# A change to a kernel

A Trainium2 kernel in raw Bass. Each change is traced through the code before it is run; then its result is given, and at the end why.

## The inputs

From the reference program:

~~~python
kernel_name = 'mk_xattn_ffn_d2_seqx_r8_412e62'
~~~

The reference program's inputs, by name, type and shape:

~~~text
x: float32 [8, 128, 256]
ctx_2048: float32 [8, 128, 256]
L0_xattn_encoding: float32 [2, 1, 1, 256, 8]
L0_xattn_Wq: float32 [128, 128]
L0_xattn_bq: float32 [128]
L0_xattn_Wk: float32 [128, 128]
L0_xattn_bk: float32 [128]
L0_xattn_Wv: float32 [128, 128]
L0_xattn_bv: float32 [128]
L0_xattn_Wm: float32 [128, 128]
L0_xattn_bm: float32 [128]
L0_ffn_router_weight: float32 [16, 256]
L0_ffn_e_bias: float32 [16]
L0_ffn_w_up: float32 [16, 256, 128]
L0_ffn_w_down: float32 [16, 128, 256]
L0_ffn_shared_up: float32 [256, 512]
L0_ffn_shared_down: float32 [512, 256]
L1_xattn_Wq: float32 [256, 256]
L1_xattn_Wk: float32 [256, 256]
L1_xattn_Wv: float32 [256, 256]
L1_ffn_W: float32 [256, 256]
L1_ffn_bias: float32 [256]
L1_ffn_rw1: float32 [64, 256]
L1_ffn_rb1: float32 [64]
L1_ffn_rw2: float32 [32, 64]
L1_ffn_rb2: float32 [32]
L1_ffn_A: float32 [16, 16, 256]
L1_ffn_B: float32 [16, 256, 16]
L1_ffn_gates: float32 [16]
~~~

## The kernel

This version passes the check below. Parts that the changes do not touch are left out, as marked.

~~~python
import itertools
import math
from contextlib import ExitStack
import numpy as np
import concourse.bass as bass
from concourse import mybir
F32 = mybir.dt.float32
BF16 = mybir.dt.bfloat16
I32 = mybir.dt.int32
ALU = mybir.AluOpType
ACT = mybir.ActivationFunctionType
AX_X = mybir.AxisListType.X
P = 128
NB = 8
# ... lines 15 to 18 left out
SCALE = HD ** -0.5
TERMS = 6
ROWS = 64
# ... lines 22 to 27 left out
INTER = 128
SHARED = 512
NCH = NE + SHARED // INTER
TOK = NB * P
HALF = TOK // 2
RH = 64
# ... lines 34 to 47 left out
    def then(self, ins):
        self.n += 1
        ins.then_inc(self.sem, 1)
        self.eng.wait_ge(self.sem, self.base + self.n)
# ... lines 52 to 56 left out
def build(nc, t, out):
    with ExitStack() as ctx:
# ... lines 59 to 111 left out
        before = sb("before", [P, P], BF16)
# ... lines 113 to 152 left out
        nrb1 = sb("nrb1", [2 * RH, 2])
        eh = sb("eh", [2 * RH, HALF // 2])
# ... lines 155 to 168 left out
        misc_free = sem("misc_free")
# ... lines 170 to 279 left out
        def tile_w(n, t_):
            at = 2 * (n % 2) + t_
            return f32_of(qstk[0])[:, at * D:(at + 1) * D]
# ... lines 283 to 291 left out
        def gather_buf(b, k):
            at = (2 * b + k) * D + (2 * b + k >= NB) * (NCH - NE) * INTER
            return wup.rearrange("p f e i -> p (f e i)")[:, at:at + D]
# ... lines 295 to 339 left out
            if isinstance(b, int):
                return start + sum(count(uses, steps, flags, x) for x in range(b))
            per = count(uses, steps, flags, 1)
            return start + count(uses, steps, flags, 0) - per + per * b
        CHUNK = NCH // 4
        FFN_IN = 16 * (2 * 4 + 2)
        B_EARLY = 6
        N_SHARED = NCH - NE
        SHARED_OF = ((0, 4), (4, 2), (6, 2))
        B_END = A_END
        C_PRO = [("v", 0), ("xT", 0), ("q", 0), ("xT", 1), ("q", 1), ("qT", 0), ("qT", 1)]
        C_GONE = [("v", 0), ("xT", 0), ("xT", 1), ("q", 0), ("qT", 0), ("q", 1), ("qT", 1)]
        C_BANK = {("v", 0): 4, ("xT", 0): 5, ("q", 0): 6, ("xT", 1): 0, ("q", 1): 1, ("qT", 0): 2, ("qT", 1): 2}
        def pro_bank(kind, b):
            return psum[:, C_BANK[kind, b], :]
        def pro_full(kind, b):
            return B_END + C_PRO.index((kind, b)) + 1
        def pro_gone(kind, b):
            return B_END + C_GONE.index((kind, b)) + 1
# ... lines 359 to 365 stand in the diff
                u += {1: [("xT", 2)], 3: [("q", 2)], 4: [("v", 1)], 6: [("qT", 2)]}.get(spot, [])
            u += [("qT", b + 2)] if spot == 3 and 0 < b < NB - 2 else []
            u += [("o", b - 1)] if spot == 4 and b else []
# ... lines 369 to 375 stand in the diff
        def bank_of(*use):
            return misc(C_FIRST + USES.index(use))
        def by_act(use):
            return use[0] in ("dxT", "wide", "v", "xT") and use != ("v", 1)
        def gone_v(*use):
            assert not by_act(use)
            return C_FIRST + len([x for x in USES[:USES.index(use) + 1] if not by_act(x)])
        def gone_a(*use):
            assert by_act(use)
            return len([x for x in USES[:USES.index(use) + 1] if by_act(x)])
        def wait_gone(engine, use):
            if by_act(use):
                engine.wait_ge(x_copied, gone_a(*use))
            else:
                engine.wait_ge(misc_free, gone_v(*use))
        def d_xn(b):
            return sq[:, (b % 2) * D:(b % 2 + 1) * D] if b % 4 >= 2 else xn[b % 2][:]
        N_RAW = 3
        def raw(b):
            return prob[2][:, b * 2 * D:(b + 1) * 2 * D] if b < 2 else f32_of(qstk[2])[:, 0:2 * D]
        def wide_bank(b):
            return bank_of("wide", 7) if b == 7 else psum[:, b - N_RAW, :]
# ... lines 398 to 406 stand in the diff
        def y_banks(c):
            return psum[:, 2:4, :] if c == 0 else psum[:, 7:8, :]
        def shared_rows(c):
            first, n = SHARED_OF[c]
            return slice(first * P, (first + n) * P)
        def shared_width(c):
            return SHARED_OF[c][1] * P
        def stack_rows(par, ten, half):
            return scr[par, ten].rearrange("(k r) n -> r k n", r=P)[:, 4 * half:4 * half + 4, :]
        def parts_count(b):
            return 96 * (b // SETS + 1) + 16 * (b % SETS == 0)
        def ones_of(eng, par):
            halves = vt[par][:].rearrange("m a (g t j) r -> m (a g) t j r", g=2, t=2)
            eng.memset(halves[:, :, 0, :, 24:25], 1.0)
            eng.memset(halves[:, :, 1, :, 17:18], 1.0).then_inc(pv_free, 1)
        def add_factors(eng):
            eng.tensor_tensor(qk[:], rope_ab[:, 0], rope_ab[:, 1], ALU.add).then_inc(qk_ready, 1)
        def take_rest(eng, par):
            eng.tensor_tensor(qk_rest[:], qk[:], parts[par][:, :, 0, :], ALU.subtract).then_inc(rest_done, 1)
        def take_third(eng, par, tens=slice(0, 2)):
# ... lines 427 to 430 left out
        def _(sp):
# ... lines 432 to 481 left out
            def max_rows(b, half, ready):
                sp.wait_ge(misc_free, ready)
                sp.dma_start(qstk[b % SETS][MAX_ROW:MAX_ROW + 41:8, 4 * half:4 * half + 4, :],
                             mT[:, half, :]).then_inc(mrow_in[half], 16)
            def rows_at(b, half):
                max_rows(b, half, A_AT["maxT", b, half] + 1)
            sp.wait_ge(fill_out, 16 * 2 * SETS)
            first_to_dram()
            sp.wait_ge(parts_out[0], parts_count(0))
            for half in range(2):
                sp.dma_start(qstk[0][:, 4 * half:4 * half + 4, :], stack_rows(0, 0, half)).then_inc(stack_in[0][half], 16)
            parts_to_dram(1)
            for half in range(2):
                stack_from_dram(1, half)
            max_rows(0, 0, PRO_AT["maxT", 0, 0] + 1)
            parts_to_dram(2)
            rows_at(0, 1)
            for half in range(2):
# ... lines 500 to 507 stand in the diff
                rows_at(6, half)
            for dst, name in ((wr, "wr"), (rows, "rows")):
                sp.dma_start(dst[:], t[name]).then_inc(ffn_in, 16)
            for half in range(2):
                rows_at(7, half)
            for dst, name in ((wc[:], "wc"), (wd[:], "wd"), (wb[:], "wb"), (w1[:], "w1"), (w2[:], "w2"),
                              (nrb1[:, 0:1], "rb1")):
                sp.dma_start(dst, t[name]).then_inc(w2_in, 16)
            def keys_c_to_dram(b):
                src = k_parts(b // 2)[:, b % 2]
                rows_c = key_scr[b].rearrange("(c t) n -> c t n", t=8)
                for first, n in ((0, 3), (3, 2), (5, 3)):
                    sp.dma_start(rows_c[:, first:first + n, :], src[:, 0:n, :]).then_inc(k_out, 16)
            def keys_c_from_dram(b):
                if b >= SETS:
                    sp.wait_ge(st_full, NB * PAIRS + (b - SETS) * C_STEPS + 4)
                for half in range(2):
                    sp.dma_start(kstk[b % SETS][:, 4 * half:4 * half + 4, :],
# ... lines 526 to 580 left out
        def _(pe):
# ... lines 582 to 592 left out
            def max_scores(par, pair, banks):
                for nb in range(2):
                    for s in range(2):
                        rows = slice(ROWS * s, ROWS * s + ROWS)
# ... lines 597 to 606 left out
            def scores(b, k, first=False):
# ... lines 608 to 611 left out
                for mb in range(2):
                    for s in range(2):
                        rows = slice(ROWS * s, ROWS * s + ROWS)
# ... lines 615 to 633 left out
            def turn_x(b):
                pe.wait_ge(xn_ready, NB + b + 1)
                if b < 2:
                    pe.wait_ge(misc_free, A_END)
# ... lines 638 to 646 left out
            for use in PROLOGUE[1:]:
                kind, b = use[0:2]
                u = PRO_AT[use]
                if u + banks_of(use) > 3:
                    pe.wait_ge(misc_free, u - 3 + banks_of(use))
# ... lines 652 to 668 left out
            def a_use(use, bank, u):
                kind, b = use[0:2]
                pe.wait_ge(misc_free, u - 3 + banks_of(use))
# ... lines 672 to 805 left out
            experts = []
            for n in range(2 * N_SHARED):
                down(n // N_SHARED, n % N_SHARED)
                if n + 2 < 2 * N_SHARED:
                    up((n + 2) // N_SHARED, (n + 2) % N_SHARED)
                if n in (3, 4):
                    pe.wait_ge(owner_ready, 1)
                    experts.extend(counted(mybir.EngineType.PE, 16 * (n - 3), min(16 * (n - 2), TILES)))
            def products_wide(b, bank):
                pe.wait_ge(x_copied, gone_a("dxT", b))
                for f in range(2):
                    last = nc.tensor.matmul(bank, xnT[:, f, b * P:(b + 1) * P], wd[:, f, :], start=(f == 0), stop=(f == 1))
                return last
            def d_use(kind, n, bank):
                if kind == "dxT":
                    pe.wait_ge(xn_ready, 3 * NB + n + 1)
                    transposes([d_xn(n)[:, f * P:(f + 1) * P] for f in range(2)], bank)
                elif kind == "wide":
                    products_wide(n, bank).then_inc(misc_full, 1)
# ... lines 825 to 837 stand in the diff
                    last.then_inc(misc_full, 1)
            def wait_bank(use):
                i = USES.index(use)
                if i < 2:
                    pe.wait_ge(misc_free, C_FIRST + i - 1)
                else:
                    wait_gone(pe, USES[i - 2])
            def c_use(kind, b, bank):
                if kind == "xT":
                    pe.wait_ge(xn_ready, 2 * NB + b + 1)
                    transposes([xn[b % 2][:, f * P:(f + 1) * P] for f in range(2)], bank)
                elif kind == "q":
                    if b < 2:
                        pe.wait_ge(misc_free, pro_gone("xT", b))
                    else:
                        wait_gone(pe, ("xT", b))
                    for f in range(2):
                        last = nc.tensor.matmul(bank[:, 0:D], xT1[:, f, :], wc[:, f, 0:D], start=(f == 0), stop=(f == 1))
                    last.then_inc(misc_full, 1)
# ... lines 857 to 866 left out
            def scores_c(b, k):
# ... lines 868 to 874 left out
                if b == 0 and k < 2:
                    pe.wait_ge(stacked_a, k + 1)
                    pe.wait_ge(misc_free, pro_gone("q", 1) if k == 0 else pro_gone("qT", 1))
                if b == 0 and k % 2:
                    pe.wait_ge(stacked_v, k // 2 + 1)
                for pp in range(2):
                    for ch in range(2):
                        for s in range(2):
                            at, rows = 2 * pp + ch, slice(ROWS * s, ROWS * s + ROWS)
                            last = nc.tensor.matmul(exp_buf(k)[:, s, at * P:(at + 1) * P],
# ... lines 885 to 888 left out
            def pv_c(b, par, k):
# ... lines 890 to 893 left out
                for pp in range(2):
                    for j in range(4):
                        h = 4 * pp + j
                        at = 4 * (j % 2) + 2 * pp + j // 2
                        g = 2 * (k % 2) + pp
                        last = nc.tensor.matmul(pv_bank(k // 2)[32 * j:32 * j + 32, g * P:(g + 1) * P],
                                                v[:, 8 * k + h, 8:40], prob[k % 2][:, at * P:(at + 1) * P],
# ... lines 901 to 952 left out
            def place_queries(part, made):
                pe.wait_ge(made, NB + 1)
                for g, kp in itertools.product(range(4), range(2)):
                    rows = slice(32 * g, 32 * g + 32)
# ... lines 957 to 970 left out
            pe.wait_ge(misc_free, pro_gone("q", 0))
# ... lines 972 to 978 left out
            pe.wait_ge(misc_free, pro_gone("q", 1))
# ... lines 980 to 982 left out
            def ring(*use):
                wait_bank(use)
                (d_use if use[0] in ("dxT", "wide", "dh", "dlg") else c_use)(*use, bank_of(*use))
            for b in range(NB):
                for spot in range(2 * C_STEPS):
# ... lines 988 to 992 left out
                    elif b + 1 < NB:
                        scores_c(b + 1, 0)
                    for use in c_uses(b, spot):
                        ring(*use)
            def wide(b):
                products_wide(b, wide_bank(b)).then_inc(wide_done, 1)
            def flip_wxa(b):
                if b >= 2:
                    pe.wait_ge(wt_done, b - 1)
                    pe.wait_ge(result, min(b - 1, N_RAW))
                pe.wait_ge(wxa_done, b + 1)
                for f in range(2):
                    last = nc.tensor.transpose(psum[:, 6 + b % 2, f * P:(f + 1) * P], wxa[b % 4][:, f * P:(f + 1) * P],
                                               eye[:])
                last.then_inc(wt_full, 1)
            def delta(b):
                pe.wait_ge(wt_done, b + 1)
                for f in range(2):
# ... lines 1011 to 1038 stand in the diff
                    flip_wxa(b + 1)
                delta(b)
        @block.scalar
        def _(act):
            def exps(b, k):
                act.wait_ge(st_full, b * PAIRS + k + 1)
                nc.scalar.activation(prob[(b * PAIRS + k) % 3][:], exp_buf(k).rearrange("p a n -> p (a n)"), ACT.Exp,
                                     scale=SCALE).then_inc(exp_done, 1)
            def first_parts(b):
                act.wait_ge(qk_ready, b + 2)
                if b >= 2:
                    act.wait_ge(parts_out[(b - 2) % SETS], parts_count(b - 2))
                nc.scalar.copy(parts[b % 2][:, :, 0, :], qk[:]).then_inc(hi_done, 1)
            def second_parts(b):
                act.wait_ge(rest_done, b + 1)
                nc.scalar.copy(parts[b % 2][:, :, 1, :], qk_rest[:]).then_inc(mid_done, 1)
            def take_values(b):
                u = A_AT["v+wm", b - 1]
                act.wait_ge(misc_full, u + 1)
# ... lines 1058 to 1068 left out
            def up_weights(first):
                e = slice(first, first + CHUNK)
                act.dma_start(wup[:, :, e, :], t["wup"][:, :, e, :]).then_inc(ffn_in, 16)
            def down_weights(first):
                e = slice(first, first + CHUNK)
# ... lines 1074 to 1111 left out
            nc.scalar.activation(sc[:], sc[:], ACT.Exp, scale=-1.0).then_inc(sig_ready, 1)
# ... lines 1113 to 1145 left out
            for n in range(TILE_PAIRS):
                if n + 1 < TILE_PAIRS:
                    take_weights(n + 1)
                wide = len(tiles_of(n)) * P
                act.wait_ge(u_full, n + 1)
                nc.scalar.activation(rel[n % 2][:, 0:wide], psum[:, n % 2, 0:wide], ACT.Relu).then_inc(r_done, 1)
                act.wait_ge(r_done, n + 1)
                nc.scalar.activation(act2[n % 2][:, 0:wide], rel[n % 2][:, 0:wide], ACT.Square).then_inc(s_done, 1)
# ... lines 1154 to 1165 left out
            def guess_roots(b):
                act.wait_ge(ss_ready, b + 1)
                nc.scalar.activation(log_s[:], ss[b % 2][:], ACT.Ln, bias=eps_v[:, b:b + 1], scale=1.0
                                     ).then_inc(log_done, 1)
                act.wait_ge(log_done, 2 * b + 1)
                nc.scalar.activation(guess[b % 2][:, 0, :], log_s[:], ACT.Exp, bias=lead[:], scale=-0.5
# ... lines 1172 to 1181 left out
            def second_parts_c(gone, par):
                act.wait_ge(misc_free, gone)
                nc.scalar.copy(parts[par][:, 0, 1, :], qk_rest[:, 0, :]).then_inc(mid_done, 1)
            def take_xT_c(b):
                act.wait_ge(misc_full, full("xT", b))
                nc.scalar.copy(xT1[:], bank_of("xT", b)[:, 0:D].rearrange("p (f n) -> p f n", f=2)).then_inc(x_copied, 1)
            def take_v_c(b):
                act.wait_ge(misc_full, full("v", b))
                act.wait_ge(pv_done, NB * QUADS + (b - 1) * C_STEPS)
                nc.scalar.copy(vt[b % 2][:].rearrange("m a h r -> m (a h) r")[:, :, 8:16],
                               bank_of("v", b)[:, 0:D].rearrange("m (h d) -> m h d", d=HD)).then_inc(x_copied, 1)
            def stack_placed(g):
                act.wait_ge(placed, g + 1)
                nc.scalar.copy(qstk[0][:, 2 * g:2 * g + 2, :].rearrange("p k n -> p (k n)"), psum[:, 4 + g, :]
                               ).then_inc(stacked_a, 1)
            def pro_split(b):
                act.wait_ge(parts_out[b], parts_count(NB - 2 + b))
                first_parts_c(pro_full("qT", b), pro_bank("qT", b), b, None)
                second_parts_c(pro_gone("qT", b), b)
            squares(0, pro_full("q", 0), pro_bank("q", 0))
            guess_roots(0)
            squares(1, pro_full("q", 1), pro_bank("q", 1))
            pro_split(0)
            guess_roots(1)
            for g in (0, 2):
                stack_placed(g)
# ... lines 1208 to 1214 stand in the diff
                nc.scalar.copy(xnT[:, :, b * P:(b + 1) * P], bank_of("dxT", b)[:, 0:D].rearrange("p (f n) -> p f n", f=2)
                               ).then_inc(x_copied, 1)
            def take_wide(b):
                act.wait_ge(misc_full, full("wide", b))
                nc.scalar.copy(raw(b), bank_of("wide", b)).then_inc(x_copied, 1)
            def guess_ln(j, first, n):
                blocks = slice(first, first + n)
                act.wait_ge(ln_ready, j + 1)
                nc.scalar.activation(ln_log[:, blocks], ln_v[:, blocks], ACT.Ln).then_inc(ln_step, 1)
                act.wait_ge(ln_step, 3 * j + 1)
                nc.scalar.activation(ln_g[:, 0, blocks], ln_log[:, blocks], ACT.Exp, bias=lead[:], scale=-0.5
                                     ).then_inc(ln_step, 1)
                act.wait_ge(ln_step, 3 * j + 2)
                nc.scalar.activation(ln_g[:, 1, blocks], ln_g[:, 0, blocks], ACT.Square).then_inc(ln_step, 1)
            def gap_exp(c):
                act.wait_ge(gap_done, c + 1)
                nc.scalar.activation(top_i[:, 0:4], top_i[:, 0:4], ACT.Exp).then_inc(egap_done, 1)
            for b in range(NB):
                for k in range(C_STEPS):
                    act.wait_ge(st_full, NB * PAIRS + b * C_STEPS + k + 1)
                    nc.scalar.activation(prob[k % 2][:], exp_buf(k).rearrange("p a n -> p (a n)"), ACT.Exp,
                                         scale=SCALE).then_inc(exp_done, 1)
                    if k == 0:
                        if b == 1:
                            first_parts_c(full("qT", 2), bank_of("qT", 2), 0, 0)
                            second_parts_c(gone_v("qT", 2), 0)
                        if 0 < b < NB - 2:
                            squares(b + 2, full("q", b + 2), bank_of("q", b + 2))
                        if b == 6:
                            take_dxT(0)
                            take_dxT(1)
                        if b == 7:
                            guess_ln(1, 4, 2)
                    if k == 1:
                        if 0 < b < NB - 2:
                            guess_roots(b + 2)
                        if b + 1 < NB and by_act(("v", b + 1)):
                            take_v_c(b + 1)
                        if b == 6:
                            take_dxT(2)
                            take_dxT(3)
                        if b == 0 and by_act(("xT", 2)):
                            take_xT_c(2)
                    if k == 2:
                        if b == 0:
                            squares(2, full("q", 2), bank_of("q", 2))
                        if b == 5:
                            guess_ln(0, 0, 4)
                        if 0 < b < NB - 2:
# ... lines 1264 to 1272 stand in the diff
                        elif b < NB - 2:
                            second_parts_c(gone_v("qT", b + 2), b % 2)
                        if b + 3 < NB and by_act(("xT", b + 3)):
# ... lines 1276 to 1296 stand in the diff
            gap_exp(1)
            for b in range(2, NB):
                take_wxa(b)
        @block.gpsimd
        def _(pool):
            steps = Steps(pool, pool_step)
            def rotate(ready):
                pool.wait_ge(misc_free, ready)
                add_factors(nc.gpsimd)
            def rest(b, par):
                pool.wait_ge(hi_done, b + 1)
                take_rest(nc.gpsimd, par)
            def third(b, par):
                pool.wait_ge(mid_done, b + 1)
                take_third(nc.gpsimd, par)
            def negate(ready, half):
                pool.wait_ge(misc_free, ready)
                part = [mpart[:, half].rearrange("n b (s q p) -> n b s q p", s=2, q=3)[:, :, :, q, :] for q in range(3)]
                m, x, zero = (v.rearrange("n b (s p) -> n b s p", s=2) for v in (mneg[:, half], mx[:, half], zeros[:]))
                steps.then(nc.gpsimd.tensor_tensor(m, zero, x, ALU.subtract))
# ... lines 1317 to 1352 left out
            for b in range(NB):
# ... lines 1354 to 1357 left out
                if b + 3 < NB:
                    rotate(A_AT["k", b + 3] + 1)
                    rest(b + 3, (b + 3) % 2)
                    if b + 4 < NB:
                        pool.wait_ge(misc_free, PRO_AT["q", 2] + 1 if b == 0 else A_AT["q", b + 2] + 1)
# ... lines 1363 to 1380 left out
            for g, (part, (first, n)) in itertools.product(range(4), enumerate(((0, 3), (3, 2), (5, 1)))):
                rows_g = slice(32 * g, 32 * g + 32)
# ... lines 1383 to 1393 left out
                    nc.gpsimd.indirect_dma_start(gather_buf(b, k), None, sorted_y, row_of(y_slots, k, b)
                                                 ).then_inc(gathered[b], 16)
            for p in range(CTX_PAIRS):
                pool.wait_ge(k_mid, p + 1)
                nc.gpsimd.tensor_tensor(k_parts(p)[:, :, 2, :], qk_rest[:], k_parts(p)[:, :, 1, :], ALU.subtract
                                        ).then_inc(k_lo, 1)
            def third_c(b):
                pool.wait_ge(mid_done, NB + b + 1)
                take_third(nc.gpsimd, b % 2, 0)
            pool.wait_ge(y_slots_ready, 1)
            for r in range(OUT_DEPTH):
                pool.wait_ge(y_stored[r], 16 * times_of(r, TILE_PAIRS, OUT_DEPTH))
            for b in range(6):
                gather(b)
            third_c(0)
            for b in (6, 7):
                gather(b)
            for b in range(1, NB):
                third_c(b)
# ... lines 1413 to 1419 stand in the diff
                    pool.wait_ge(x_copied, gone_a("wide", b))
                    last = nc.gpsimd.tensor_tensor(xall[:, b, :], xall[:, b, :], raw(b)[:, 0:D], ALU.add)
                last.then_inc(based, 1)
        @block.vector
        def _(dve):
            steps = Steps(dve, dve_step)
            def rsqrt(o, var, scale, eps, n, work=None):
                v, a = work or (rs_v[:, 0:n], rs_a[:, 0:n])
                steps.then(nc.vector.tensor_scalar(v, var, scale * ROOT_GAIN ** 2,
                                                   eps if not isinstance(eps, float) else eps * ROOT_GAIN ** 2,
                                                   ALU.mult, ALU.add))
                steps.then(nc.vector.tensor_scalar(o.bitcast(I32), v.bitcast(I32), -0.5, float(RSQRT_GUESS),
                                                   ALU.mult, ALU.add))
                for gain in (1.0, STEP_GAIN):
                    steps.then(nc.vector.tensor_tensor(a, o, v, ALU.mult))
                    steps.then(nc.vector.tensor_tensor(a, a, o, ALU.mult))
                    steps.then(nc.vector.scalar_tensor_tensor(out=a, in0=a, scalar=-10 / 3 * gain, in1=a,
                                                              op0=ALU.add, op1=ALU.mult))
                    steps.then(nc.vector.scalar_tensor_tensor(out=o, in0=a, scalar=5.0 * gain ** 2, in1=o,
# ... lines 1439 to 1462 left out
            def factors(ten, bank):
# ... lines 1464 to 1467 left out
                last.then_inc(misc_free, 1)
# ... lines 1469 to 1471 left out
            def row_max(pair, s, bank):
                half, p4 = pair // 4, pair % 4
                nc.vector.tensor_reduce(mx[:, half, :, 4 * s + p4:4 * s + p4 + 1],
                                        bank.rearrange("n (b m) -> n b m", b=2), AX_X, ALU.max).then_inc(misc_free, 1)
            def take_maxT(half, bank):
                nc.vector.tensor_copy(mT[:, half, :], bank.bitcast(BF16)[0:24, 0:D]).then_inc(misc_free, 1)
# ... lines 1478 to 1481 left out
            def flip(b):
# ... lines 1483 to 1485 left out
                nc.vector.reciprocal(den[:].rearrange("p (x t) -> p x t", t=2),
# ... lines 1487 to 1504 left out
            for use in PROLOGUE:
# ... lines 1506 to 1508 left out
                if kind == "cb":
                    nc.vector.tensor_scalar(cb[:], misc(u)[:, 0:1], cols[:, 5:6], None, ALU.add).then_inc(misc_free, 1)
                elif kind == "v":
                    take_values(0, misc(u)).then_inc(misc_free, 1)
# ... lines 1513 to 1517 left out
                else:
# ... lines 1519 to 1521 left out
                    if (kind, b) == ("q", 0):
                        dve.wait_ge(misc_free, u + 1)
# ... lines 1524 to 1536 left out
            def a_use(use, bank, u):
# ... lines 1538 to 1553 left out
                else:
                    if b + 1 < NB:
                        dve.wait_ge(v_taken, b + 1)
                    if b:
                        add_output(b - 1, bank).then_inc(misc_free, 1)
                    else:
                        nc.vector.drain().then_inc(misc_free, 1)
            for b in range(NB):
                for spot in range(2 * PAIRS):
# ... lines 1563 to 1576 left out
                    if spot == 9 and b == NB - 1:
                        dve.wait_ge(misc_free, A_AT["v+wm", b] + 1)
# ... lines 1579 to 1616 left out
            steps.then(nc.vector.reciprocal(sc[:], sc[:]))
# ... lines 1618 to 1674 left out
            def expert_weights():
# ... lines 1676 to 1682 left out
                steps.then(nc.vector.reciprocal(top[1][:], top[0][:]))
# ... lines 1684 to 1687 left out
            steps.then(nc.vector.tensor_scalar(nrb1[:, 1:2], nrb1[:, 0:1], -1.0, None, ALU.mult))
# ... lines 1689 to 1746 left out
            def scale_queries(b, bank):
# ... lines 1748 to 1753 left out
                nc.vector.tensor_tensor(heads(qkn[:, 0]), heads(bank[:, 0:D]),
                                        rs[:].unsqueeze(2).broadcast_to((P, 32, HD)), ALU.mult).then_inc(misc_free, 1)
            def c_use(kind, par, bank, b):
                if kind == "xT":
                    nc.vector.tensor_copy(xT1[:], bank[:, 0:D].rearrange("p (f n) -> p f n", f=2)
                                          ).then_inc(misc_free, 1)
                elif kind == "q":
# ... lines 1761 to 1764 left out
                    elif b == 7:
                        dve.wait_ge(misc_free, gone_v("o", 3))
                        ln_stats(0, 4)
                    scale_queries(b, bank)
                elif kind == "qT":
# ... lines 1770 to 1773 left out
                    nc.vector.tensor_tensor(qk_rest[:, 0, :], bank[:, 0:D], parts[par][:, 0, 0, :], ALU.subtract
                                            ).then_inc(misc_free, 1)
                elif kind == "v":
                    nc.vector.tensor_copy(vt[par][:].rearrange("m a h r -> m (a h) r")[:, :, 8:16],
                                          bank[:, 0:D].rearrange("m (h d) -> m h d", d=HD)).then_inc(misc_free, 1)
                else:
                    nc.vector.tensor_tensor(rows_of(b), bank[:, 0:D], rows_of(b), ALU.add).then_inc(misc_free, 1)
            def divide_c(b, i):
# ... lines 1782 to 1785 left out
                steps.then(nc.vector.reciprocal(den[:, 0:16], cells[:, :, HD]))
# ... lines 1787 to 1838 left out
            def filled(*use):
                dve.wait_ge(misc_full, full(*use))
                return bank_of(*use)
            def ln_stats(first, n):
                blocks = slice(first, first + n)
                steps.then(bn_stats_of(first, n))
                for b in range(first, first + n):
                    last = nc.vector.bn_aggr(mv[:, b, :], stats[:, b, :])
                steps.then(last)
                nc.vector.tensor_scalar(ln_v[:, blocks], mv[:, blocks, 1], float(HD), HD * LN_EPS, ALU.mult, ALU.add
                                        ).then_inc(ln_ready, 1)
            def ln_roots(j, first, n):
                blocks = slice(first, first + n)
                dve.wait_ge(ln_step, 3 * j + 3)
                steps.then(nc.vector.tensor_tensor(rs_a[:, blocks], ln_v[:, blocks], ln_g[:, 1, blocks], ALU.mult))
                steps.then(nc.vector.scalar_tensor_tensor(out=rstd[:, blocks], in0=rs_a[:, blocks], scalar=3 * HD / KAPPA,
                                                          in1=ln_g[:, 0, blocks], op0=ALU.subtract, op1=ALU.mult,
                                                          reverse0=True))
            def ln_normalize(b):
                if b >= 4:
                    dve.wait_ge(misc_full, full("dxT", b - 4))
# ... lines 1860 to 1871 stand in the diff
                row = rows[:, NE:2 * NE].unsqueeze(1).broadcast_to((P, 4, NE))
                nc.vector.tensor_tensor(lg, bank[:, 0:4 * NE].rearrange("p (b e) -> p b e", e=NE), row, ALU.add
                                        ).then_inc(misc_free, 1)
            def first_picks(n):
                lg, h0 = sel_s[:, 0:4, :], hot[0][:, 0:4, :]
                dve.wait_ge(misc_free, gone_v("dlg", n))
                pick(h0, top[0][:, 0:4], lg, 4, NE)
                drop(lg, h0)
            def second_picks():
                lg, h1 = sel_s[:, 0:4, :], hot[1][:, 0:4, :]
                pick(h1, top[1][:, 0:4], lg, 4, NE)
                nc.vector.tensor_tensor(top_i[:, 0:4], top[1][:, 0:4], top[0][:, 0:4], ALU.subtract
                                        ).then_inc(gap_done, 1)
            def weights_of(c):
                h0, h1 = hot[0][:, 0:4, :], hot[1][:, 0:4, :]
                dve.wait_ge(egap_done, c + 1)
                steps.then(nc.vector.tensor_scalar(top[0][:, 0:4], top_i[:, 0:4], 1.0, None, ALU.add))
                steps.then(nc.vector.reciprocal(top[0][:, 0:4], top[0][:, 0:4]))
                steps.then(nc.vector.tensor_tensor(top[1][:, 0:4], top_i[:, 0:4], top[0][:, 0:4], ALU.mult))
                steps.then(nc.vector.tensor_tensor(h0, h0, spread(top[0][:, 0:4], 4, NE), ALU.mult))
                steps.then(nc.vector.tensor_tensor(h1, h1, spread(top[1][:, 0:4], 4, NE), ALU.mult))
                steps.then(nc.vector.tensor_tensor(comb[:, 4 * c:4 * c + 4, :], h0, h1, ALU.add))
            for b in range(NB):
                for spot in range(2 * C_STEPS):
                    if spot in (3, 7):
                        divide_c(b, spot // 7)
                    if b == 5 and spot == 3:
                        ln_roots(0, 0, 4)
                        ln_normalize(0)
                        ln_normalize(1)
                    for kind, n in c_uses(b, spot):
                        if by_act((kind, n)) or kind == "dh":
# ... lines 1904 to 1915 stand in the diff
                    if spot == 4 and b + 4 < NB:
                        add_experts(b + 4, 1)
                    if b == 5 and spot == 4:
                        ln_normalize(2)
                        ln_normalize(3)
                    if b == 6 and spot == 4:
# ... lines 1922 to 1929 stand in the diff
                else:
                    dve.wait_ge(x_copied, gone_a("wide", b))
                if b >= 4:
                    dve.wait_ge(wt_full, b - 3)
                src = raw(b) if b < N_RAW else wide_bank(b)
                nc.vector.tensor_tensor(wxa[b % 4][:].rearrange("p (e r) -> p e r", e=NE),
                                        src[:, D:2 * D].rearrange("p (e r) -> p e r", e=NE),
                                        spread(comb[:, b, :], NE, D // NE), ALU.mult).then_inc(wxa_done, 1)
            def finish(b):
                dve.wait_ge(delta_done, b + 1)
                dve.wait_ge(based, b + 1)
                nc.vector.tensor_tensor(xall[:, b, :], delta_bank(b), xall[:, b, :], ALU.add).then_inc(result, 1)
            dve.wait_ge(misc_free, gone_v("o", 6))
            ln_stats(6, 1)
# ... lines 1944 to 1955 stand in the diff
            take_logits(1)
# ... lines 1957 to 1970 stand in the diff
    a = {k: np.asarray(v) for k, v in inp.items()}
    half, p4, s, d = np.meshgrid(np.arange(2), np.arange(4), np.arange(2), np.arange(HD), indexing="ij")
    c0 = (16 * d + 8 * half + 4 * s + p4).ravel()
    c0_rot = (16 * (d ^ 1) + 8 * half + 4 * s + p4).ravel()
    dd = d.ravel()
    k_, s_, d_ = np.meshgrid(np.arange(PAIRS), np.arange(2), np.arange(HD), indexing="ij")
    v0 = (16 * d_ + 8 * (k_ // 4) + 4 * s_ + k_ % 4).ravel()
    j_, g_, e_ = np.meshgrid(np.arange(4), np.arange(4), np.arange(HD), indexing="ij")
    kk = 2 * g_ + j_ // 2
    o0 = (16 * e_ + 8 * (kk // 4) + 4 * (j_ % 2) + kk % 4).ravel()
    wq, wk, wv, wm = (a[f"L0_xattn_W{x}"] for x in "qkvm")
    bq, bk, bv, bm = (a[f"L0_xattn_b{x}"] for x in "qkvm")
    wa = np.concatenate([wq[c0].T, wq[c0_rot].T, wk[c0].T, wk[c0_rot].T, wv[v0].T, wm[:, o0].T], axis=1)
    sign = np.where(dd % 2, 1.0, -1.0).astype(np.float32)
    one = (((np.arange(P) % 16) >= 5) & ((np.arange(P) % 16) < 11)).astype(np.float32)
    cols = np.stack([bq[c0], bq[c0_rot], bk[c0], bk[c0_rot], bv[o0], bm, sign, one], axis=1)
    enc = a["L0_xattn_encoding"].reshape(2, D, HD)
    rope = np.concatenate([enc[0].T[dd], enc[1].T[dd]], axis=1)
    bf16 = mybir.dt.np(BF16)
# ... lines 1990 to 2027 left out
~~~

## The check

Each version is built for the chip and then run in the instruction-level simulator with its race detector on. The run must end, and the outputs must be finite and agree with the reference within bounds. A version can fail by a data race, a semaphore race, a deadlock, NaN or inf, wrong values, a read of memory that it has not written, or a refusal by the build. The simulator fills memory that was never written with NaN and refuses most reads of bytes that still belong to an earlier tile.

## Change 1, to the kernel above

~~~diff
--- before.py
+++ after.py
@@ -359,7 +359,7 @@
         C_STEPS = 4
         C_FIRST = B_END + len(C_PRO)
         D_EARLY = {(5, 7): [("dxT", 0), ("dxT", 1)], (6, 1): [("dxT", 2), ("dxT", 3)], (6, 3): [("wide", 0)],
-                   (6, 5): [("dh", 0)], (7, 1): [("dlg", 0)], (7, 3): [("dxT", 4), ("dxT", 5)], (7, 5): [("dh", 1)]}
+                   (6, 5): [("dh", 0)], (7, 3): [("dlg", 0)]}
         def c_uses(b, spot):
             u = [("v", b + 1)] if spot == 0 and 0 < b < NB - 1 else []
             if b == 0:
@@ -369,7 +369,8 @@
             u += [("xT", b + 3)] if spot == 5 and b + 3 < NB else []
             u += [("q", b + 3)] if spot == 7 and b + 3 < NB else []
             return u + D_EARLY.get((b, spot), [])
-        D_USES = [("o", 7), ("dxT", 6), ("dxT", 7), ("dh", 2), ("wide", 1), ("dlg", 1), ("wide", 2), ("wide", 7)]
+        D_USES = [("wide", 1), ("o", 7), ("dxT", 4), ("dxT", 5), ("dxT", 6), ("dxT", 7), ("dh", 1), ("wide", 2),
+                  ("dlg", 1), ("wide", 7)]
         USES = [use_ for b_ in range(NB) for spot_ in range(2 * C_STEPS) for use_ in c_uses(b_, spot_)] + D_USES
         def full(*use):
             return C_FIRST + USES.index(use) + 1
@@ -398,9 +399,7 @@
         def delta_bank(b):
             return psum[:, 6 + b % 2, D:2 * D] if b < N_RAW else wide_bank(b)[:, 0:D]
         def dh_blocks(n):
-            return ((0, 1, 2, 3), (4, 5), (6, 7))[n]
-        def dh_cols(n):
-            return (slice(0, 2 * P), slice(0, P), slice(P, 2 * P))[n]
+            return range(4 * n, 4 * n + 4)
         def xt_bank(b):
             return psum[:, 4 + b % 2, :]
         wm_bank, lg_bank, rank_bank = psum[:, 6, 0:D], psum[:, 7, 0:NB * NE], psum[:, 6, 0:P + NE]
@@ -500,8 +499,8 @@
                 stack_from_dram(2, half)
             for b in range(5):
                 rows_at(b + 1, 0)
+                rows_at(b + 1, 1)
                 parts_to_dram(b + 3)
-                rows_at(b + 1, 1)
                 for half in range(2):
                     stack_from_dram(b + 3, half)
             for half in range(2):
@@ -825,13 +824,13 @@
                 elif kind == "dh":
                     pe.wait_ge(x_copied, gone_a("dxT", dh_blocks(n)[-1]))
                     for i, b in enumerate(dh_blocks(n)):
-                        at = dh_cols(n).start + i // 2 * P
+                        at = i // 2 * P
                         for f in range(2):
                             last = nc.tensor.matmul(bank[RH * (i % 2):RH * (i % 2) + RH, at:at + P], w1[:, f, :],
                                                     xnT[:, f, b * P:(b + 1) * P], start=(f == 0), stop=(f == 1))
                     last.then_inc(misc_full, 1)
                 else:
-                    pe.wait_ge(misc_free, gone_v("dh", 2 * n))
+                    pe.wait_ge(misc_free, gone_v("dh", n))
                     for j in range(4):
                         last = nc.tensor.matmul(bank[:, j * NE:(j + 1) * NE], eh[:, (j // 2) * P:(j // 2 + 1) * P],
                                                 w2[:, j % 2, :], start=True, stop=True)
@@ -1011,28 +1010,28 @@
                     last = nc.tensor.matmul(delta_bank(b), wxaT[b % 2][:, f, :], wb[:, f, :],
                                             start=(f == 0 and b < N_RAW), stop=(f == 1), skip_group_check=True)
                 last.then_inc(delta_done, 1)
+            ring("wide", 1)
+            ring("o", 7)
             pe.wait_ge(exp_done, NB * (PAIRS + C_STEPS) + 1)
             wide(3)
-            ring("o", 7)
             wide(4)
-            ring("dxT", 6)
-            ring("dxT", 7)
-            ring("dh", 2)
-            ring("wide", 1)
+            for b in range(4, NB):
+                ring("dxT", b)
+            ring("dh", 1)
+            wide(5)
+            ring("wide", 2)
             ring("dlg", 1)
-            ring("wide", 2)
             pe.wait_ge(pv_free, 3 * NB + 2)
             flip_wxa(0)
             flip_wxa(1)
+            wide(6)
             delta(0)
             delta(1)
-            wide(5)
             flip_wxa(2)
             flip_wxa(3)
+            ring("wide", 7)
             delta(2)
             delta(3)
-            wide(6)
-            ring("wide", 7)
             flip_wxa(4)
             for b in range(4, NB):
                 if b + 1 < NB:
@@ -1208,7 +1207,7 @@
             pro_split(1)
             def silu_exp(n):
                 act.wait_ge(misc_full, full("dh", n))
-                nc.scalar.activation(eh[:, dh_cols(n)], bank_of("dh", n)[:, dh_cols(n)], ACT.Exp, bias=nrb1[:, 1:2], scale=-1.0
+                nc.scalar.activation(eh[:], bank_of("dh", n)[:, 0:2 * P], ACT.Exp, bias=nrb1[:, 1:2], scale=-1.0
                                      ).then_inc(eh_done, 1)
             def take_dxT(b):
                 act.wait_ge(misc_full, full("dxT", b))
@@ -1264,9 +1263,6 @@
                             first_parts_c(full("qT", b + 2), bank_of("qT", b + 2), b % 2, (b + 1) // 2)
                         if b == 6:
                             take_wide(0)
-                        if b == 7:
-                            take_dxT(4)
-                            take_dxT(5)
                     if k == 3:
                         if b == 0:
                             guess_roots(2)
@@ -1276,21 +1272,19 @@
                             take_xT_c(b + 3)
                         if b == 6:
                             silu_exp(0)
-                        if b == 7:
-                            silu_exp(1)
             def take_wxa(b):
                 act.wait_ge(wt_full, b + 1)
                 if b >= 2:
                     act.wait_ge(delta_done, b - 1)
                 nc.scalar.copy(wxaT[b % 2][:], psum[:, 6 + b % 2, 0:D].rearrange("p (f n) -> p f n", f=2)
                                ).then_inc(wt_done, 1)
+            take_wide(1)
             guess_ln(2, 6, 1)
             guess_ln(3, 7, 1)
-            take_dxT(6)
-            take_dxT(7)
-            silu_exp(2)
+            for b in range(4, NB):
+                take_dxT(b)
+            silu_exp(1)
             gap_exp(0)
-            take_wide(1)
             take_wide(2)
             take_wxa(0)
             take_wxa(1)
@@ -1413,7 +1407,7 @@
             for b in range(NB):
                 pool.wait_ge(xn_ready, 3 * NB + b + 1)
                 if b == 4:
-                    pool.wait_ge(misc_free, gone_v("dh", 2))
+                    pool.wait_ge(misc_free, gone_v("dh", 1))
                 last = nc.gpsimd.tensor_tensor(xall[:, b, :], xall[:, b, :], rows[:, 4 * NE:4 * NE + D], ALU.add)
                 if b < N_RAW:
                     steps.then(last)
@@ -1860,12 +1854,11 @@
                 nc.vector.tensor_scalar(d_xn(b), xall[:, b, :], mv[:, b, 0:1], rstd[:, b:b + 1], ALU.subtract, ALU.mult
                                         ).then_inc(xn_ready, 1)
             def silu(n):
-                at = dh_cols(n)
                 dve.wait_ge(eh_done, n + 1)
-                steps.then(nc.vector.tensor_scalar(eh[:, at], eh[:, at], 1.0, None, ALU.add))
-                steps.then(nc.vector.reciprocal(eh[:, at], eh[:, at]))
-                nc.vector.scalar_tensor_tensor(out=eh[:, at], in0=bank_of("dh", n)[:, at], scalar=nrb1[:, 0:1],
-                                               in1=eh[:, at], op0=ALU.add, op1=ALU.mult).then_inc(misc_free, 1)
+                steps.then(nc.vector.tensor_scalar(eh[:], eh[:], 1.0, None, ALU.add))
+                steps.then(nc.vector.reciprocal(eh[:], eh[:]))
+                nc.vector.scalar_tensor_tensor(out=eh[:], in0=bank_of("dh", n)[:, 0:2 * P], scalar=nrb1[:, 0:1],
+                                               in1=eh[:], op0=ALU.add, op1=ALU.mult).then_inc(misc_free, 1)
             def take_logits(n):
                 bank = filled("dlg", n)
                 lg = sel_s[:, 0:4, :]
@@ -1904,12 +1897,7 @@
                             continue
                         if kind == "dlg":
                             take_logits(n)
-                            ln_roots(1, 4, 2)
-                            ln_normalize(4)
-                            ln_normalize(5)
                             continue
-                        if kind == "o" and b == 7:
-                            first_picks(0)
                         if kind == "v" and b:
                             dve.wait_ge(pv_done, NB * QUADS + b * C_STEPS)
                         c_use(kind, n % 2, filled(kind, n), n)
@@ -1922,8 +1910,6 @@
                         dve.wait_ge(misc_free, gone_v("o", 5))
                         ln_stats(4, 2)
                         silu(0)
-                    if b == 7 and spot == 5:
-                        silu(1)
             def weigh(b):
                 if b >= N_RAW:
                     dve.wait_ge(wide_done, b - N_RAW + 1) if b < 7 else dve.wait_ge(misc_full, full("wide", 7))
@@ -1944,12 +1930,16 @@
             c_use("o", 1, filled("o", 7), 7)
             dve.wait_ge(misc_free, gone_v("o", 7))
             ln_stats(7, 1)
+            ln_roots(1, 4, 2)
+            ln_normalize(4)
+            ln_normalize(5)
             ln_roots(2, 6, 1)
             ln_normalize(6)
             ln_roots(3, 7, 1)
             ln_normalize(7)
+            first_picks(0)
             second_picks()
-            silu(2)
+            silu(1)
             weights_of(0)
             weigh(0)
             weigh(1)
@@ -1957,14 +1947,16 @@
             first_picks(1)
             weigh(2)
             weigh(3)
+            second_picks()
             finish(0)
+            weights_of(1)
             finish(1)
-            second_picks()
-            weights_of(1)
+            weigh(4)
+            weigh(5)
             finish(2)
+            weigh(6)
             finish(3)
-            for b in range(4, NB):
-                weigh(b)
+            weigh(7)
             for b in range(4, NB):
                 finish(b)
 def layouts(inp):
~~~

### Trace

1. The hunks in order.
- `D_EARLY` loses `("dxT",4)`, `("dxT",5)` and the early `("dh",1)`; `("dlg",0)` moves from (7,1) to (7,3).
- `D_USES` becomes wide 1, o 7, dxT 4 to 7, dh 1, wide 2, dlg 1, wide 7. This sets the misc bank rotation and the counts on `misc_full`, `misc_free`, `x_copied`.
- `dh_blocks(n)` is `range(4n, 4n+4)`; `dh_cols` goes.
- SP: `rows_at(b+1,1)` is issued before `parts_to_dram(b+3)`.
- PE: `at = i // 2 * P`; dlg waits on `gone_v("dh", n)`; the tail is reordered.
- ACT: `silu_exp` takes all of `eh`; the block 7 takes move to the tail; `take_wide(1)` comes first there.
- Pool: the wait at b == 4 names dh 1.
- DVE: `silu` is full width; `ln_roots(1,4,2)`, two normalizations and `first_picks(0)` move to the tail; the last weigh and finish calls are interleaved.

2. Does each engine follow the new `USES`? The last entries are dh 0 (6,5), dlg 0 (7,3), o 6 (7,4), then `D_USES`. PE tail rings: wide 1, o 7, dxT 4,5,6,7, dh 1, wide 2, dlg 1, wide 7. That is the list; `wide(3)` to `wide(6)` increment `wide_done` and do not shift `misc_full`. ACT takes wide 1, dxT 4 to 7, wide 2, in list order. DVE increments `misc_free` for dlg 0, o 6, o 7, dh 1 (`silu(1)`), dlg 1, in list order. All three counts match.

3. Bank rotation. `wait_bank` waits on `USES[i - 2]`. wide 1 waits for dlg 0, o 7 for o 6, dxT 4 for wide 1, dxT 5 for o 7, dxT 6 and 7 for dxT 4 and 5, dh 1 for dxT 6, wide 2 for dxT 7, dlg 1 for dh 1, wide 7 for wide 2. Each use is consumed by work not later than its waiter needs. The tail now has ten entries and the early set seven, so the parity of wide 7 may flip. Can it meet a flip in bank 6 or 7? The definition of `misc` is left out, but the flips at `6 + b % 2` are gated by `pv_free`, and that pairing is consistent with those banks being the PV banks, apart from the rotation. Nothing printed makes the new parity collide.

4. One `eh` buffer, two trips. May ACT's second write meet PE's reads for dlg 0? `silu_exp(1)` waits `misc_full >= full("dh",1)`, whose count includes the earlier dlg 0. The Trainium skill's TensorE page says that matmuls start and complete in program order. The reads are over. `eh_done` reaches 1 and then 2, matching `n + 1`.

5. Shapes for n = 1. Blocks 4,5,6,7 go to rows 0:64, 64:128, 0:64, 64:128, columns 0, 0, 128, 128. dlg takes columns `(j//2)*P` and `w2[:, j % 2]`, so j = 0..3 gives blocks 4..7 and `comb[:, 4:8]`. Each dh group closes before the next `start`, so a cleared written bit harms no open sum.

6. The layernorm tail. `ln_ready` rises for j = 0, 1, 2, 3 in DVE order, with j = 1 still at (6,4). ACT guesses in the same order. DVE's `ln_roots(1)` waits `ln_step >= 6` and reads blocks 4:6, while guesses 2 and 3 write blocks 6 and 7. They are disjoint. `ln_normalize` 4, 5, 6, 7 increments `xn_ready` to 29..32, as PE expects; their buffers are `xn[0]`, `xn[1]` and the `sq` halves, guarded by dxT 0..3 being full.

7. The picks. `take_logits(0)` writes `sel_s` at (7,3); `first_picks(0)` waits `gone_v("dlg",0)` on DVE's own count, then `second_picks()` follows directly. Does `drop` finish before the next `pick` reads `lg`? The helpers `pick` and `drop` are left out; no printed line shows a gap. `top_i`: DVE writes, `gap_done` 1, ACT exp, `egap_done` 1, `weights_of(0)` reads with steps. The second writing comes after those steps, and ACT's `gap_exp(1)` waits `gap_done` 2. `take_logits(1)` follows `egap_done` 1, hence the first picks' reads.

8. Can the first part of the tail hang? ACT: `take_wide(1)` needs wide 1, which needs only dlg 0 gone and dxT 1 copied. `guess_ln(3)` needs o 7, which PE rings next. DVE normalizes 4..7, PE turns them, ACT copies, dh 1 runs, `silu_exp(1)` runs. `gap_exp(0)` needs `second_picks()`, placed before `silu(1)`. No cycle.

9. Can the end hang? DVE: weigh 0,1, logits 1, weigh 2,3, picks, finish 0, weights 1, finish 1, weigh 4,5, finish 2, weigh 6, finish 3, weigh 7, finish 4..7. finish 0 needs delta 0, after flips 0, 1 and `wide(6)`. `weights_of(1)` needs `egap_done` 2; `gap_exp(1)` comes after `take_wxa(1)`, which needs weigh 1 only. Flip 2 needs result 1; flip 3 needs result 2 and weigh 3. weigh 4 needs `wt_full` 1 and `wide_done` 2; weigh 5 needs 2 and 3. finish 2 needs delta 2, after flip 3 and wide 7. weigh 6 needs `wt_full` 3 and `wide_done` 4. weigh 7 needs `wt_full` 4. Flip 4 needs result 3, given by finish 2. The chain moves to the end.

10. PSUM overlap there. The skill's PSUM page says two engines must stay apart per bank and quadrant. Flip 2 into bank 6 waits until finish 0 has read bank 6 (`result` 1); flip 3 likewise for bank 7; flip 4 for finish 2. `wide(5)` and `wide(6)` write banks 2 and 3, last read by the exp of step 3; `wide(5)` sits behind dxT copies that ACT makes after those exps, and behind the unchanged `exp_done` wait. `delta(3)` to `delta(7)` accumulate on banks with no later `start` after their wide product.

11. `wxa[b % 4]`: weigh 4 waits `wt_full` 1, so the read of slot 0 is over; weigh 7 waits 4. `raw(1)` is written earlier than before, into `prob[2]`, which the second attention loop does not use (`prob[k % 2]`). Pool waits `gone_a("wide", b)` before reading each.

12. SP reorder. Does `parts_to_dram(b+3)` feed `maxT(b+1,1)`? Stack b+3 is not needed for block b+1's maxima, and ACT's reuse of that `parts` slot waits on it only for block b+5. Half 0 was already sent ahead of the parts wait, to the same stack and from its own half of `mT`. Most of that schedule is left out; no printed line closes a cycle.

13. Forecast: the counts, buffers and waits agree. The riskiest new access is the full-width `eh` write in `silu_exp(1)`, closed by `act.wait_ge(misc_full, full("dh", n))`. Remaining doubt lies in the unseen `misc`, `pick`, `drop` and SP schedule. The version should pass.

Verdict before the run: it passes the check (chance of passing: 86 in 100).

### Result

The version deadlocked.

~~~text
DeadlockException: Deadlock detected!
simulate(): machine quiescent with 34 timeline(s) still parked — deadlock:
  core 0 I-3483: parked on SemWait { wait: SyncWait { sync_type: semaphore, id: 174, ant_name: Some("x_copied"), wait_mode: sem_ge_imm, wait_value: Some(19), wait_reg: None }, receive_overhead_ns: 29 }
  core 0 I-402: parked on SemWait { wait: SyncWait { sync_type: semaphore, id: 178, ant_name: Some("result"), wait_mode: sem_ge_imm, wait_value: Some(1), wait_reg: None }, receive_overhead_ns: 0 }
  core 0 I-4564: parked on SemWait { wait: SyncWait { sync_type: semaphore, id: 110, ant_name: Some("misc_full"), wait_mode: sem_ge_imm, wait_value: Some(219), wait_reg: None }, receive_overhead_ns: 8 }
[cut]
~~~

## Trying a fix

The cut message first shows a wait for `x_copied` 19. In `USES`, ACT-taken entries through wide 0 number 17: twelve v and xT, four dxT, one wide. Wide 1 makes 18, so 19 is `gone_a("dxT", 4)`, the wait in `products_wide(4)`. The change leaves `wide(4)` before the loop that rings dxT 4. PE waits for ACT's copy of a transpose that PE has not issued. ACT likely waits for it on `misc_full` 219; `result` 1 cannot come. Moving `("dxT", 4)` out of `D_EARLY` exposed this. The product must follow dxT 4. Placing it after the dxT loop adds no blocking wait, since dxT 6 already waits for 19, and keeps `wide_done` in the order 3, 4, 5. The printed `wide(5)`, `wide(6)` and wide 7 already follow their transposes.

~~~diff
--- before.py
+++ after.py
@@ -1015,7 +1015,7 @@
             pe.wait_ge(exp_done, NB * (PAIRS + C_STEPS) + 1)
             wide(3)
-            wide(4)
             for b in range(4, NB):
                 ring("dxT", b)
+            wide(4)
             ring("dh", 1)
             wide(5)
~~~

PE now issues dxT 4 before asking for its copy, so ACT can reach count 19. `wide(4)` still follows the `exp_done` wait, uses bank 1, and increments `wide_done` second; `weigh(4)` needs it only later. No `USES` count or buffer changes. The remaining tail chain through picks, flips and finishes closes on paper. A race previously hidden by the deadlock, especially inside the left-out `pick` and `drop`, is the main remaining risk, and a small one. Chance of passing: 88 in 100.

The patched version passed the check.

The pass confirms that `wide(4)` standing ahead of the `dxT` rings was the fault and that no second one lay behind it in the simulator; the patched version was not run on a chip. The patch cures the cycle and keeps the whole change. It gives up a little freedom: of the transposes, `wide(4)` needs only `dxT` 4, yet it now follows the ring of `dxT` 7. The SP hunk was not tested alone. That ACT waits for `misc_full` 219 remains a guess, since `C_FIRST` rests on left-out lines.

## Why change 1 failed

The rule comes from the code: an in-order queue must not wait for work that depends on a later instruction of the same queue. In the passing kernel `("dxT", 4)` stood in `D_EARLY` at (7, 3) and `take_dxT(4)` in block 7, so the transpose was issued before the tail began. The Trainium skill lists unsatisfiable semaphore waits as a cause of kernel hangs, so a chip would hang too (not run).

The trace in hindsight. Step 8 went wrong: "PE turns them, ACT copies, dh 1 runs". It passed from `ring("o", 7)` to the `dxT` rings without stopping at `wide(3)` and `wide(4)`, which stand between. Step 2 had named these calls, but only to say that they "do not shift `misc_full`"; step 10 asked only about banks, and only for `wide(5)` and `wide(6)`. That they need nothing still to be made was assumed.

The body of `products_wide` is printed and names its wait. Step 1 had listed the removal of `("dxT", 4)` from `D_EARLY`, which should have led to every reader of `gone_a("dxT", 4)`.

Step 13's claim that "the counts, buffers and waits agree" is therefore false. Step 3 left the parity open ("may flip"): the printed uses number 50 before and 49 after, so the parity of `wide` 7 does flip. The patched version keeps that order of uses and passed.

To carry over. When a use is moved later in an in-order engine queue, find every wait on its completion count or on work that depends on it, including those inside helpers such as `products_wide`, and check that none is issued on that queue before the use itself.
